# A change to a kernel

A Trainium2 kernel in raw Bass. Each change is traced through the code before it is run; then its result is given, and at the end why.

## The inputs

From the reference program:

~~~python
kernel_name = 'mk_xattn_ffn_d1_seqx_r4_b6be1d'
~~~

The reference program's inputs, by name, type and shape:

~~~text
x: float32 [8, 512, 256]
ctx_1024: float32 [8, 64, 256]
L0_xattn_Wq: float32 [256, 16, 64]
L0_xattn_bq: float32 [16, 64]
L0_xattn_Wk: float32 [256, 16, 64]
L0_xattn_bk: float32 [16, 64]
L0_xattn_Wv: float32 [256, 16, 64]
L0_xattn_bv: float32 [16, 64]
L0_xattn_Wo: float32 [16, 64, 256]
L0_xattn_bo: float32 [256]
L0_ffn_wq: float32 [256, 256]
L0_ffn_wk: float32 [256, 256]
L0_ffn_wv: float32 [256, 256]
L0_ffn_wo: float32 [256, 256]
L0_ffn_w1: float32 [256, 1024]
L0_ffn_w2: float32 [1024, 256]
L0_ffn_w3: float32 [256, 1024]
L0_ffn_attn_norm_w: float32 [256]
L0_ffn_ff_norm_w: float32 [256]
L0_ffn_moe_norm_w: float32 [256]
L0_ffn_router_w: float32 [256, 8]
L0_ffn_ew1: float32 [8, 256, 256]
L0_ffn_ew2: float32 [8, 256, 256]
L0_ffn_ew3: float32 [8, 256, 256]
~~~

## The kernel

This version passes the check below. Parts that the changes do not touch are left out, as marked.

~~~python
from contextlib import ExitStack
import concourse.bass as bass
from concourse import mybir
ALU = mybir.AluOpType
ACT = mybir.ActivationFunctionType
AX = mybir.AxisListType
F32 = mybir.dt.float32
F32R = mybir.dt.float32r
BF16 = mybir.dt.bfloat16
P = 128
B, S, D = 8, 512, 256
T = S // P
KD = D // P
CH, CHD, CK = 16, 64, 64
PAIRS = CH // 2
H, HD = 16, 16
NREP = 6
KREP = NREP * HD
MROWS = 3
G = H // 4
FF = 1024
FB = FF // P
E, EH = 8, 256
EB = EH // P
EPS = 1e-5
REG = S * B + P
MT = 2 * S * B // P + E
EW = (2 * KD + EB) * D
MASKED = -1e30
PBUF = 4
EW_EARLY = 4
Q_PART = (0, 0, 1, 1, 0, 2)
K_PART = (0, 1, 0, 1, 2, 0)
PER = dict(
# ... lines 35 to 37 left out
    pT_ps=8, pT_sb=8, pv_ps=4, xb=1, x1=4, mv2=4, rstd2=4, xn2=4, xT2=2, xn2T=2,
    qk_ps=4, part1=4, rest1=4, part2=4, part3=4, v_ps=4, v_sb=4, lg=4,
    q_out=96, k_out=96, rep_q=96, rep_k=96,
    gmax=1, gexp=1, mask=1, rank_ps=1, slot=1, slot_copy=1, scat=256, dve_step=36, pool_a=5,
    a_ps=44, a_max=44, m_part=3, mT_ps=3, mT_sb=3, m_row=144,
    b_ps=20, b_exp=20, av_ps=4, av_sb=4, avT_ps=4, o_rec=4, o_nrm=4,
    oT_ps=2, oT_sb=2, wo_ps=2, wo_sq=2, wo_ri=1, wo_n=2, h=1, yb=1, hT_ps=2, hT_sb=2, hT_lo=2,
    fu_ps=8, fu_th=8, fu_u=8, fu_g=8, fd_ps=8, fd_sq=1, fd_ri=1, fd_n=1, y=1, y_out=16, pool_f=2,
)
AHEAD = dict(fd_n=1, fd_ps=1, y=1, y_out=16)
def maxima(hp):
    return [("max", hp, t) for t in range(T)]
STEPS = [
# ... lines 51 to 72 left out
def steps_of(attention, net):
    if attention:
        return [s for s in STEPS if net or s[0][0] != "f"]
    return [("f_out_t", G - 1), ("f_o_turn",), ("f_wo",), ("f_o_norm",), ("f_h_turn",)]
def ending():
    order = []
    for m in range(FB + 1):
        if m < FB:
            order += [("fu", m)]
        if m >= 1:
            order += [("fd", m - 1), ("gate", m - 1), ("mix", m - 1), ("mix_sq", m - 1)]
        if m >= 2:
            order += [("mix_y", m - 2)]
    order += [("mix_y", B - 1)]
    return order + [("f_end",), ("f_scale",)]
EARLY = 5 * T
SHIFTS = ((0, 8), (8, 12), (12, 16))
def rep_at(h):
    return h % (H // KD) * KD + h // (H // KD)
def up_banks(b, m):
    return (0, 1) if b is None and m % 2 else (4, 5)
def score_segments(j):
    order = (0, 1, 3, 2) if j % 2 == 0 else (2, 0, 1, 3)
    at = j * 1280
    found = []
    for kb in order:
        n = S - kb * P
        found.append((kb, at, n))
        at += n
    return found
def xattn_ffn(nc, A, out):
    per = PER
    counted = {}
    with ExitStack() as ctx:
        def sb(name, shape, dt=F32):
            return ctx.enter_context(nc.sbuf_tensor(name, shape, dt))
        def sem(name):
            return ctx.enter_context(nc.semaphore(name))
        reps_free = sem("reps_free")
        sems = {n: sem(n) for n in per}
        kv_out = [sem(f"p0_kv_out{i}") for i in range(4)]
        p0 = {n: sem("p0_" + n) for n in ("w_first", "bias_ps", "w_early", "w_mid", "w_late", "norms", "split_hi", "split", "ident", "const", "iota", "tr_ps", "tr_sb", "kv_ps", "kv_sb", "bk")}
        moe = {n: sem("moe_" + n) for n in ("table_step", "table", "ids_off", "ids", "ew_in", "zero", "xs_free", "xT_ps", "xT", "up_ps", "th", "u", "g", "gT_ps", "gT", "dn_ps", "eo")}
        xs_in = [sem(f"xs_in{i}") for i in range(4)]
        ids_in = [sem(f"ids_in{i}") for i in range(4)]
        eo_out = [sem(f"eo_out{i}") for i in range(4)]
        fin = {n: sem("fin_" + n) for n in ("gated", "mix", "sq", "eps", "ri", "scaled", "y", "y_in", "out")}
        got = [sem(f"got{i}") for i in range(PBUF)]
# ... lines 121 to 149 left out
        pad_ids = sb("pad_ids", [P, E + 1], mybir.dt.uint32)
        ids_all = sb("ids_all", [P, 2 * B * T], mybir.dt.uint32)
        zeros = sb("zeros", [P, D])
# ... lines 153 to 156 left out
        def part(a, n):
            return room[:, a:a + n]
# ... lines 159 to 174 left out
        bias_in = part(14336 + 3 * 512, P)[0:3 * PAIRS, :]
        kv_st = part(14336, 2048).rearrange("p (i n) -> p i n", i=4)
        ew = part(0, E * EW)
        base2 = E * EW
        xs = part(base2, 4 * D).rearrange("p (i n) -> p i n", i=4)
        xsT = part(base2 + 1024, 2 * D).rearrange("p (i n) -> p i n", i=2)
        e_th = part(base2 + 1536, 2 * D).rearrange("p (i n) -> p i n", i=2)
        e_uu = part(base2 + 2048, 2 * D).rearrange("p (i n) -> p i n", i=2)
        e_g = part(base2 + 2560, 2 * D).rearrange("p (i n) -> p i n", i=2)
        e_gT = part(base2 + 3072, 2 * D).rearrange("p (i n) -> p i n", i=2)
        eo = part(base2 + 3584, 4 * D).rearrange("p (i n) -> p i n", i=4)
        xin = sb("xin", [P, T, D])
        x1 = sb("x1", [P, T, D])
        xn = sb("xn", [P, T, D])
        yb = sb("yb", [P, T, D])
        xnT = sb("xnT", [P, KD, S])
        xn2T = sb("xn2T", [P, KD, S])
# ... lines 192 to 219 left out
        lg, g_a, g_b, g_c, mask1, mask2, mask, pos = (small[:, i, :, :] for i in range(8))
        g1 = sb("g1", [P, 8, T])
        maskb = sb("maskb", [P, T, E], BF16)
        ahead = sb("ahead", [P, T + 1, E])
        idx_f = sb("idx_f", [P, T, 2])
        idx_u = sb("idx_u", [P, T * 2], mybir.dt.uint32)
        ids_now = sb("ids_now", [P, T * 2], mybir.dt.uint32)
        ids_in_sb = sb("ids_in_sb", [P, 4], mybir.dt.uint32)
        ids_off = sb("ids_off", [P, 4], mybir.dt.uint32)
        ids_u = sb("ids_u", [P, 4], mybir.dt.uint32)
        spare_off = sb("spare_off", [P, MT], mybir.dt.uint32)
# ... lines 231 to 243 left out
        table = sb("table", [P, 2, MT], mybir.dt.uint32)
# ... lines 245 to 247 left out
        pair = part(0, PBUF * 2 * T * D).rearrange("p (i t k d) -> p i t k d", i=PBUF, t=T, k=2)
        mixed = part(8192, PBUF * T * D).rearrange("p (i t d) -> p i t d", i=PBUF, t=T)
        squares_e = part(12288, PBUF * T * D).rearrange("p (i t d) -> p i t d", i=PBUF, t=T)
        y_home = [part(16896 + i * T * D, T * D).rearrange("p (t d) -> p t d", t=T) for i in range(B - 1)]
        ss_e = sb("ss_e", [P, PBUF, T])
        se_e = sb("se_e", [P, PBUF, T])
        ri_e = sb("ri_e", [P, PBUF, T])
        ps = ctx.enter_context(nc.psum_tensor("ps", [P, 8 * 512], F32))
        def bank(i, n=512, at=0):
            return ps[:, i * 512 + at:i * 512 + at + n]
        def internal(name, shape, dt=F32):
            return nc.dram_tensor(name, shape, dt, kind="Internal").ap()
        kt_d = internal("kt_d", (PAIRS, P, B * CK))
        vt_d = internal("vt_d", (PAIRS, P, B * CK))
        parts_d = internal("parts_d", (3, 2, P, KD, S), BF16)
        y_d = internal("y_d", (B, P, T, D))
        xs_d = internal("xs_d", (E * REG + P, D))
        ids_d = internal("ids_d", (E * REG + P, 1), mybir.dt.uint32)
        pair_d = internal("pair_d", (2 * B * S + (E + 1 + MT) * P, D))
        def done(ins, name, n=1):
            counted[name] = counted.get(name, 0) + n
            return ins.then_inc(sems[name], n)
        def need(eng, b, name, k):
            eng.wait_ge(sems[name], b * per[name] + k + AHEAD.get(name, 0))
        def before(eng, b, name):
            if not (isinstance(b, int) and b == 0):
                eng.wait_ge(sems[name], b * per[name] + AHEAD.get(name, 0))
        def carry_wait():
            nc.vector.memset(spare[:, :], 0.0)
        def in_batches(eng, walk, before_last=lambda: None):
            walk(0, None)
            for b in range(1, B):
                walk(b, b - 1)
            before_last()
            walk(None, B - 1)
        def walked(b, c, end=False):
            return ending() if end else steps_of(b is not None, c is not None)
        def in_tiles(eng, walk, peeled=1):
            for q in range(peeled):
                walk(q, q == 0, False)
            with eng.Fori(peeled, MT // 4 - 1, 1) as q:
                walk(q, False, False)
            walk(MT // 4 - 1, False, True)
        x_v = A["x"].rearrange("b (t p) d -> b p t d", p=P)
        o_v = out.rearrange("b (t p) d -> b p t d", p=P)
        def at_batch(v, b):
            return v[b:b + 1, :, :, :].rearrange("a p t d -> p (a t) d") if isinstance(b, int) else v[bass.ds(b, 1), :, :, :].rearrange("a p t d -> p (a t) d")
        def span(b, n):
            return slice(b * n, (b + 1) * n) if isinstance(b, int) else bass.ds(b * n, n)
        block = ctx.enter_context(nc.Block())
        @block.sync
        def _(sp):
            def load_x(b):
                before(sp, b, "xb")
                before(sp, b, "xn1")
                done(sp.dma_start(xin[:, :, :], at_batch(x_v, b)), "x_in", 16)
# ... lines 304 to 306 left out
            for dst, src, name in ((wq_c, "L0_xattn_Wq", "w_first"), (wk_c, "L0_xattn_Wk", "w_early"), (wv_c, "L0_xattn_Wv", "w_early")):
                for k in range(KD):
                    sp.dma_start(dst[:, k, :], A[src].rearrange("m h d -> m (h d)")[k * P:(k + 1) * P, :]).then_inc(p0[name], 16)
            sp.dma_start(wo_c[:, :, :], A["L0_xattn_Wo"].rearrange("h d m -> (h d) m").rearrange("(a p) m -> p a m", p=P)).then_inc(p0["w_mid"], 16)
            sp.dma_start(bo_bc[:, :], A["L0_xattn_bo"].partition_broadcast(P)).then_inc(p0["w_mid"], 16)
# ... lines 312 to 318 left out
            def load_late_weights():
                for dst, src in ((wq, "L0_ffn_wq"), (wk, "L0_ffn_wk")):
                    sp.dma_start(dst[:, :, :], A[src].rearrange("(k p) n -> p k n", p=P)).then_inc(p0["w_late"], 16)
                sp.dma_start(wv[:, :, 0:D], A["L0_ffn_wv"].rearrange("(k p) n -> p k n", p=P)).then_inc(p0["w_late"], 16)
                sp.dma_start(wv[:, :, D:D + E], A["L0_ffn_router_w"].rearrange("(k p) n -> p k n", p=P)).then_inc(p0["w_late"], 16)
                for dst, src in ((wo, "L0_ffn_wo"), (w13_in[0], "L0_ffn_w1"), (w13_in[1], "L0_ffn_w3"), (w2, "L0_ffn_w2")):
                    sp.dma_start(dst[:, :, :], A[src].rearrange("(k p) n -> p k n", p=P)).then_inc(p0["w_late"], 16)
                for dst, src in ((aw_bc, "L0_ffn_attn_norm_w"), (fw_bc, "L0_ffn_ff_norm_w"), (mw_bc, "L0_ffn_moe_norm_w")):
                    sp.dma_start(dst[:, :], A[src].partition_broadcast(P)).then_inc(p0["w_late"], 16)
            def batch(b, c, end=False):
                if b is not None:
                    if c is not None:
                        before(sp, b, "rep_k")
                        sp.sem_inc(reps_free, 1)
                    before(sp, b, "vw_ps")
                    for dst, src in ((k_bd, kt_d), (v_bd, vt_d)):
                        for i in range(2):
                            half = slice(i * CHD, (i + 1) * CHD)
                            done(sp.dma_start(dst[half, :, i * CK:(i + 1) * CK],
                                              src.rearrange("a p n -> p a n")[half, :, span(b, CK)]), "kv_in", 16)
                    if c is not None:
                        load_x(b)
                    else:
                        load_late_weights()
                    for a in range(4):
                        for i, name in enumerate(("part1", "part2", "part3")):
                            need(sp, b, name, a + 1)
                            done(sp.dma_start(parts_d[i, a // 2, :, a % 2, :], parts[i][:, a, :]), ("q_out", "k_out")[a // 2], 16)
                    if c is not None:
                        before(sp, b, "b_ps")
                        sp.sem_inc(reps_free, 1)
                    if c is None:
                        sp.wait_ge(p0["split"], 2)
                    need(sp, b, "k_out", per["k_out"])
                    for j in range(NREP):
                        src = parts_d[K_PART[j], 1, :, :, :].rearrange("(h d) a n -> d h (a n)", d=HD)
                        done(sp.dma_start(k_rep[j:KREP:NREP, :, :].rearrange("d (h a) n -> d h (a n)", a=KD), src), "rep_k", 16)
                    for i, (first_head, end_head) in enumerate(SHIFTS):
                        need(sp, b, "mT_sb", i + 1)
                        if i == 1 and b == B - 1:
                            need(sp, b, "pv_ps", per["pv_ps"])
                            load_experts(range(EW_EARLY))
                        for r in range(MROWS):
                            done(sp.dma_start(q_rep[KREP + r:KREP + r + 1, rep_at(first_head):rep_at(end_head - 1) + 1:KD, :], mT[r * H + first_head:r * H + end_head, i, :]), "m_row", 16)
                if b is not None and c is not None:
                    need(sp, c, "y", 1)
                    done(sp.dma_start(at_batch(y_d, c), yb[:, :, :]), "y_out", 16)
            def tiles(q, is_first, is_last):
                for i in range(4):
                    row = sp.value_load(table[0:1, 1, span(q * 4 + i, 1)], min_val=0, max_val=E * REG)
                    if not is_first:
                        sp.wait_ge(moe["xT_ps"], q * 4 + i - 3)
                        sp.sem_inc(moe["xs_free"], 1)
                    sp.dma_start(xs[:, i, :], xs_d[bass.ds(row, P), :]).then_inc(xs_in[i], 16)
            def load_experts(experts):
                for e in experts:
                    up = ew[:, e * EW:e * EW + 2 * KD * D].rearrange("p (k i n) -> p k i n", k=KD, i=2)
                    down = ew[:, e * EW + 2 * KD * D:(e + 1) * EW].rearrange("p (m n) -> p m n", m=EB)
                    for dst, w in ((up[:, :, 0, :], "L0_ffn_ew1"), (up[:, :, 1, :], "L0_ffn_ew3"), (down, "L0_ffn_ew2")):
                        sp.dma_start(dst, A[w][e, :, :].rearrange("(k p) n -> p k n", p=P)).then_inc(moe["ew_in"], 16)
            def experts_first():
                sp.wait_ge(sems["av_ps"], B * per["av_ps"])
                sp.wait_ge(sems["b_ps"], B * per["b_ps"])
                load_experts(range(EW_EARLY, E))
                sp.wait_ge(moe["table"], 2)
                for e in range(E):
                    row = sp.value_load(zero_row[0:1, e:e + 1], min_val=0, max_val=E * REG - P)
                    sp.dma_start(xs_d[bass.ds(row, P), :], zeros[:, :]).then_inc(moe["zero"], 16)
                    sp.dma_start(ids_d[bass.ds(row, P), :], pad_ids[:, e:e + 1]).then_inc(moe["zero"], 16)
                sp.dma_start(xs_d[E * REG:, :], zeros[:, :]).then_inc(moe["zero"], 16)
                sp.dma_start(ids_d[E * REG:, :], pad_ids[:, E:E + 1]).then_inc(moe["zero"], 16)
                sp.wait_ge(moe["zero"], 16 * 2 * (E + 1))
                sp.wait_ge(sems["scat"], B * per["scat"])
                tiles(0, True, False)
            in_batches(sp, batch, experts_first)
            sp.wait_ge(sems["y_out"], (B - 1) * per["y_out"] + AHEAD["y_out"])
            for q in range(1, B):
                tiles(q, False, False)
                sp.dma_start(y_home[q - 1], at_batch(y_d, q - 1)).then_inc(fin["y_in"], 16)
            with sp.Fori(B, MT // 4, 1) as q:
                tiles(q, False, False)
            sp.wait_ge(moe["dn_ps"], MT)
            for i in range(4):
                sp.wait_ge(eo_out[i], 16 * (MT // 4))
            pairs_v = pair_d[0:2 * B * S, :].rearrange("(b t p k) d -> b p t (k d)", b=B, t=T, k=2)
            def load_pair(n):
                sp.dma_start(pair[:, n % PBUF, :, :, :].rearrange("p t k d -> p t (k d)"), at_batch(pairs_v, n)).then_inc(got[n % PBUF], 16)
            def send_out(n):
                sp.wait_ge(fin["y"], n + 1)
                sp.dma_start(at_batch(o_v, n), y_home[n]).then_inc(fin["out"], 16)
            for n in range(PBUF):
                load_pair(n)
# ... lines 411 to 423 left out
        def _(pool):
# ... lines 425 to 453 left out
            g.memset(ones_b[:, :], 1.0).then_inc(p0["iota"], 1)
            g.memset(zeros[:, :], 0.0).then_inc(p0["iota"], 1)
            g.memset(ahead[:, 0, :], 0.0).then_inc(p0["iota"], 1)
            at = 0
# ... lines 458 to 462 left out
            def carry_wait():
                g.tensor_tensor(spare_p[:, :], neg_half[:, 0:1], neg_half[:, 0:1], ALU.mult)
            def batch(b, c, end=False):
                steps = {"pool_a": 0, "pool_f": 1 if end else 0}
                def rsqrt(n, dst, src, over, name, count, ve):
                    k, w = steps[count], src.shape[-1]
                    steps[count] += 1
                    done(g.tensor_tensor(ve[:, k, 0:w], src, eps[:, over, 0:w], ALU.add), count)
                    need(pool, n, count, k + 1)
                    done(g.tensor_tensor(dst, ve[:, k, 0:w], neg_half[:, 0:w], ALU.pow), name)
                def crossed(t):
                    need(pool, b, "mv2", t + 1)
                    rsqrt(b, rs2[:, t:t + 1], mv2[:, t, 1:2], 0, "rstd2", "pool_a", ve_a)
                for step in walked(b, c, end):
# ... lines 477 to 506 left out
                    elif step[0] == "slots":
                        need(pool, b, "slot", 1)
                        carry_wait()
                        for t in range(T):
                            for k in range(2):
                                done(g.indirect_dma_start(xs_d, bass.IndirectOffsetOnAxis(idx_u[:, 2 * t + k:2 * t + k + 1], 0),
                                                          xn[:, t, :], None), "scat", 16)
                                done(g.indirect_dma_start(ids_d, bass.IndirectOffsetOnAxis(idx_u[:, 2 * t + k:2 * t + k + 1], 0),
                                                          ids_now[:, 2 * t + k:2 * t + k + 1], None), "scat", 16)
                    elif step[0] == "f_end":
                        need(pool, c, "fd_sq", 1)
                        rsqrt(c, ri[:, 1, :], ss[:, 1, :], 1, "fd_ri", "pool_f", ve_f)
# ... lines 519 to 529 left out
            def tiles(q, is_first, is_last):
                for i in range(4):
                    t = q * 4 + i
                    g.tensor_copy(ids_off[:, i:i + 1], spare_off[:, span(t, 1)]).then_inc(moe["ids_off"], 1)
                    pool.wait_ge(moe["ids_off"], t + 1)
                    pool.wait_ge(ids_in[i], q * 16 + 16)
                    g.tensor_tensor(ids_u[:, i:i + 1], ids_in_sb[:, i:i + 1], ids_off[:, i:i + 1], ALU.add).then_inc(moe["ids"], 1)
                    pool.wait_ge(moe["ids"], t + 1)
                    pool.wait_ge(moe["eo"], t + 1)
                    carry_wait()
                    g.indirect_dma_start(pair_d, bass.IndirectOffsetOnAxis(ids_u[:, i:i + 1], 0), eo[:, i, :], None).then_inc(eo_out[i], 16)
            pool.wait_ge(moe["table"], 3)
            in_tiles(pool, tiles)
            for i in range(4):
                pool.wait_ge(eo_out[i], 16 * (MT // 4))
            batch(None, B - 1, end=True)
        @block.tensor
        def _(pe):
# ... lines 548 to 572 left out
            def v_at(kb, h):
                return (kb * H + h) * (HD + 1)
            def batch(b, c, end=False):
                def turn(n, src, banks, waits, name):
                    for t2 in range(2):
                        for w, count in waits(t2):
                            need(pe, n, w, count)
                        for k in range(KD):
                            for t in (2 * t2, 2 * t2 + 1):
                                last = tr(bank(banks[t2], P, (k * 2 + t % 2) * P), src[:, t, k * P:(k + 1) * P], ident[:, :])
                        done(last, name)
                def out_t(n, grp):
                    need(pe, n, "av_sb", grp + 1)
                    if grp:
                        need(pe, n, "o_nrm", grp)
                    if grp < 2:
                        need(pe, n, "mT_sb", grp + 2)
                    for t in range(T):
                        last = tr(bank(5, P, t * P), av[:, t * P:(t + 1) * P], ident[:, :])
                    done(last, "avT_ps")
# ... lines 593 to 789 left out
            def tiles(q, is_first, is_last):
                def turn_x(t, i):
                    pe.wait_ge(xs_in[i % 4], (q + i // 4) * 16 + 16)
                    if not (is_first and i < 2):
                        pe.wait_ge(moe["xT"], t - 1)
                    for k in range(KD):
                        last = tr(bank(i % 2, P, k * P), xs[:, i % 4, k * P:(k + 1) * P], ident[:, :])
                    last.then_inc(moe["xT_ps"], 1)
                def up(t, i):
                    at = pe.value_load(table[0:1, 0, span(t, 1)], min_val=0, max_val=(E - 1) * EW)
                    pe.wait_ge(moe["xT"], t + 1)
                    if not (is_first and i < 2):
                        pe.wait_ge(moe["g"], t - 1)
                    for k in range(KD):
                        last = mm(bank(2 + i % 2), xsT[:, i % 2, k * P:(k + 1) * P], ew[:, bass.ds(at + k * 2 * D, 2 * D)], start=(k == 0), stop=(k == KD - 1))
                    last.then_inc(moe["up_ps"], 1)
                def turn_g(t, i):
                    pe.wait_ge(moe["g"], t + 1)
                    if not (is_first and i < 2):
                        pe.wait_ge(moe["gT"], t - 1)
                    for k in range(EB):
                        last = tr(bank(4 + i % 2, P, k * P), e_g[:, i % 2, k * P:(k + 1) * P], ident[:, :])
                    last.then_inc(moe["gT_ps"], 1)
                def down(t, i):
                    at = pe.value_load(table[0:1, 0, span(t, 1)], min_val=0, max_val=(E - 1) * EW)
                    pe.wait_ge(moe["gT"], t + 1)
                    if not (is_first and i < 2):
                        pe.wait_ge(moe["eo"], t - 1)
                    for m in range(EB):
                        last = mm(bank(6 + i % 2, D), e_gT[:, i % 2, m * P:(m + 1) * P], ew[:, bass.ds(at + KD * 2 * D + m * D, D)], start=(m == 0), stop=(m == EB - 1))
                    last.then_inc(moe["dn_ps"], 1)
                if is_first:
                    turn_x(0, 0)
                for i in range(4):
                    t = q * 4 + i
                    up(t, i)
                    if is_first and i == 2:
                        pe.wait_ge(sems["hT_lo"], B * per["hT_lo"])
                    if not (is_first and i == 0):
                        turn_g(t - 1, (i - 1) % 4 + (0 if i else 8))
                    if not (is_last and i == 3):
                        turn_x(t + 1, i + 1)
                    if not (is_first and i < 2):
                        down(t - 2, (i - 2) % 4 + (0 if i > 1 else 8))
                if is_last:
                    turn_g(t, 3)
                    down(t - 1, 2)
                    down(t, 3)
# ... lines 838 to 840 left out
        def _(act):
            fn = nc.scalar.activation
            for i in range(6):
                act.wait_ge(p0["tr_ps"], i + 1)
                src = bank(i)
                if i < 2:
                    fn(ctxT[:, i, :], src, ACT.Copy).then_inc(p0["tr_sb"], 1)
                else:
                    k, a0 = (i - 2) // 2, (i - 2) % 2 * 4
                    fn(wqT[:, a0:a0 + 4, k * P:(k + 1) * P], src.rearrange("p (a n) -> p a n", a=4), ACT.Copy).then_inc(p0["tr_sb"], 1)
            for i in range(2 * PAIRS):
                act.wait_ge(p0["kv_ps"], i + 1)
# ... lines 853 to 856 left out
                if i % 2 == 0:
                    fn(kv_st[:, i % 4, :], bank(6 + i % 2), ACT.Identity, bias=bk[:, i // 2:i // 2 + 1], scale=CHD ** -0.5).then_inc(p0["kv_sb"], 1)
                else:
                    fn(kv_st[:, i % 4, :], bank(6 + i % 2), ACT.Identity, bias=bv[:, i // 2:i // 2 + 1]).then_inc(p0["kv_sb"], 1)
            act.wait_ge(p0["kv_sb"], 16)
            def batch(b, c, end=False):
                def spread(n, dst, banks, src_name, name):
                    for t2 in range(2):
                        need(act, n, src_name, t2 + 1)
                        done(fn(dst[:, :, t2 * 2 * P:(t2 + 1) * 2 * P], bank(banks[t2]).rearrange("p (k n) -> p k n", k=KD), ACT.Copy), name)
                for step in walked(b, c, end):
# ... lines 868 to 898 left out
                    elif kind == "qk":
# ... lines 900 to 906 left out
                        if c is None:
                            act.wait_ge(p0["w_late"], 16 * 11)
                            for w, src in zip((w1, w3), w13_in):
                                fn(w[:, 0, :, :], src, ACT.Copy).then_inc(p0["split_hi"], 1)
                        need(act, b, "rest1", 4)
                        done(fn(parts[1][:, 3, :], rest[:, 1, :], ACT.Copy), "part2")
                    elif kind == "v":
                        for t in range(T):
                            need(act, b, "lg", t + 1)
                            done(fn(v_heads[:, t, :, 0:HD], bank(t, D).rearrange("p (h d) -> p h d", h=H), ACT.Copy), "v_sb")
                    elif kind == "route":
# ... lines 918 to 927 left out
                    elif kind == "score":
                        grp, u = step[1:]
                        n = grp * 5 + u
                        need(act, b, "b_ps", n + 1)
                        if u == 0 and grp >= 2:
                            need(act, b, "av_ps", grp - 1)
                        done(fn(prob[:, grp % 2, u * 1024:(u + 1) * 1024], ps[:, n % 2 * 1024:n % 2 * 1024 + 1024], ACT.Exp), "b_exp")
                    elif kind == "value":
                        grp = step[1]
                        need(act, b, "av_ps", grp + 1)
                        if grp:
                            need(act, b, "avT_ps", grp)
                        done(fn(av[:, :], bank(4), ACT.Copy), "av_sb")
                    elif kind == "f_o_turn":
                        spread(c, oT, (6, 7), "oT_ps", "oT_sb")
                    elif kind == "f_wo":
                        for i in range(2):
# ... lines 945 to 979 left out
            def tiles(q, is_first, is_last):
                def x_out(t, i):
                    act.wait_ge(moe["xT_ps"], t + 1)
                    if not (is_first and i < 2):
                        act.wait_ge(moe["up_ps"], t - 1)
                    fn(xsT[:, i % 2, :], bank(i % 2, D), ACT.Copy).then_inc(moe["xT"], 1)
                def eo_copy(t, i, sent):
                    if sent is not None:
                        act.wait_ge(eo_out[i], sent * 16)
                    row = act.value_load(table[0:1, 1, span(t, 1)], min_val=0, max_val=E * REG)
                    act.dma_start(ids_in_sb[:, i:i + 1], ids_d[bass.ds(row, P), :]).then_inc(ids_in[i], 16)
                    act.wait_ge(moe["dn_ps"], t + 1)
                    fn(eo[:, i, :], bank(6 + i % 2, D), ACT.Copy).then_inc(moe["eo"], 1)
                if is_first:
                    x_out(0, 0)
                for i in range(4):
                    t = q * 4 + i
                    act.wait_ge(moe["up_ps"], t + 1)
                    if not (is_first and i < 2):
                        act.wait_ge(moe["u"], t - 1)
                    fn(e_th[:, i % 2, :], bank(2 + i % 2, D), ACT.Tanh, scale=0.5).then_inc(moe["th"], 1)
                    if not (is_last and i == 3):
                        x_out(t + 1, i + 1)
                    if i >= 2:
                        eo_copy(t - 2, i - 2, None if is_first else q)
                    elif not is_first:
                        eo_copy(t - 2, i + 2, None if isinstance(q, int) and q == 1 else q - 1)
                if is_last:
                    eo_copy(t - 1, 2, q)
                    eo_copy(t, 3, q)
            act.wait_ge(moe["zero"], 16 * 2 * (E + 1))
            act.wait_ge(sems["scat"], B * per["scat"])
            in_tiles(act, tiles, 2)
            batch(None, B - 1, end=True)
        @block.vector
        def _(dve):
            v = nc.vector
            dve.wait_ge(p0["bias_ps"], 1)
            for i, (dst, scale) in enumerate(((bq, 1.0), (bk, CHD ** -0.5), (bv, 1.0))):
                v.tensor_scalar(dst[:, :], bank(7, PAIRS, i * PAIRS), scale, None, ALU.mult).then_inc(p0["bk"], 1)
            dve.wait_ge(p0["bk"], 3)
            dve.wait_ge(p0["const"], 9)
            dve.wait_ge(p0["iota"], 9)
            at = 0
            for dst, n, scale in ((e_less, E, 1.0), (e_row, E, REG / 4), (tile_at, S * B // P, 1.0), (tile_no, MT, 1.0),
                                  (pad_ids, E + 1, 1.0), (ids_all, 2 * B * T, 1.0)):
                v.tensor_scalar(dst[:, :], iotas[:, at:at + n], scale, None, ALU.mult).then_inc(p0["const"], 1)
                at += n
            dve.wait_ge(p0["const"], 15)
            n_link = [0]
            def chain(ins):
                n_link[0] += 1
                ins.then_inc(moe["table_step"], 1)
                dve.wait_ge(moe["table_step"], n_link[0])
            def make_table():
                dve.wait_ge(sems["slot"], B)
                counts = ahead[:, 0, :]
                v.tensor_tensor(n_tiles[:, :], counts, e_row[:, :], ALU.add).then_inc(moe["table_step"], 1)
                n_link[0] += 1
                dve.wait_ge(moe["table_step"], n_link[0])
                v.tensor_copy(zero_row[:, :], n_tiles[:, :]).then_inc(moe["table"], 1)
                dve.wait_ge(moe["table"], 1)
                chain(v.tensor_tensor(cmp_j[:, :, :], counts.unsqueeze(2).to_broadcast([P, E, S * B // P]),
                                      tile_at[:, :].unsqueeze(1).to_broadcast([P, E, S * B // P]), ALU.is_gt))
# ... lines 1044 to 1064 left out
                chain(v.tensor_tensor(row, row, start, ALU.mult))
                v.tensor_scalar(table[:, 1, :], row, float(E * REG), None, ALU.add).then_inc(moe["table"], 1)
                chain(v.tensor_scalar(start, tile_no[:, :], total, None, ALU.is_ge))
                chain(v.tensor_tensor(start, start, tile_no[:, :], ALU.mult))
                v.tensor_scalar(spare_off[:, :], start, float(P), None, ALU.mult).then_inc(moe["table"], 1)
            def batch(b, c, end=False):
                links = [0]
                def link(ins):
                    links[0] += 1
                    done(ins, "dve_step")
                    need(dve, b, "dve_step", links[0])
                def per_tile(x):
                    return x.unsqueeze(2).to_broadcast([P, T, E])
                def per_expert(x):
                    return x.unsqueeze(1).to_broadcast([P, T, E])
                def out_t(n, grp):
                    need(dve, n, "avT_ps", grp + 1)
                    t4 = bank(5).rearrange("p (t j c) -> p t j c", t=T, j=4)
                    done(v.reciprocal(orec[:, :, :], t4[:, :, :, HD]), "o_rec")
                    need(dve, n, "o_rec", grp + 1)
                    done(v.tensor_tensor(o_tok[:, :, grp * 64:(grp + 1) * 64].rearrange("p t (j d) -> p t j d", j=4), t4[:, :, :, 0:HD],
                                         orec[:, :, :].unsqueeze(3).to_broadcast([P, T, 4, HD]), ALU.mult), "o_nrm")
                def normed(t):
                    need(dve, b, "rstd2", t + 1)
                    if t == 0 and c is not None:
                        need(dve, c, "hT_ps", 2)
                        need(dve, c, "yb", 1)
                    done(v.tensor_scalar(xn[:, t, :], x1[:, t, :], mv2[:, t, 0:1], rs2[:, t:t + 1], ALU.subtract, ALU.mult), "xn2")
                for step in walked(b, c, end):
# ... lines 1094 to 1179 left out
                        done(v.tensor_tensor(g_a, lg, per_tile(g1[:, 0, :]), ALU.subtract), "gmax")
# ... lines 1181 to 1192 left out
                        done(v.tensor_tensor(maskb[:, :, :], mask1, mask2, ALU.add), "mask")
                        done(v.tensor_copy(gate_all[:, span(b, 2 * T)], gate_b[:, :, :].rearrange("p t k -> p (t k)")), "slot_copy")
                    elif kind == "slots":
# ... lines 1196 to 1204 left out
                        before(dve, b, "scat")
                        link(v.tensor_copy(idx_u[:, :], idx_f[:, :, :].rearrange("p t k -> p (t k)")))
                        link(v.tensor_copy(ahead[:, 0, :], ahead[:, T, :]))
                        done(v.tensor_copy(ids_now[:, :], ids_all[:, span(b, 2 * T)]), "slot")
                    elif kind == "max":
                        hp, t = step[1:]
                        nmax = hp * T + t
# ... lines 1212 to 1215 left out
                            done(v.tensor_reduce(nm[:, t, 2 * hp:2 * hp + 2], pair_ps, AX.X, ALU.max, negate=True), "a_max")
# ... lines 1217 to 1219 left out
                                done(v.tensor_reduce(nm[:, t, 2 * hp + i:2 * hp + i + 1], bank(6 + i, (t + 1) * P), AX.X, ALU.max, negate=True), "a_max")
# ... lines 1221 to 1272 left out
                    elif kind == "mix_y":
# ... lines 1274 to 1281 left out
                        if n < B - 1:
                            v.tensor_tensor(y_home[n], y_home[n], mixed[:, n % PBUF, :, :], ALU.add).then_inc(fin["y"], 1)
                        else:
                            need(dve, c, "yb", 1)
# ... lines 1286 to 1303 left out
            def tiles(q, is_first, is_last):
                def g_out(t, i):
                    dve.wait_ge(moe["gT_ps"], t + 1)
                    if not (is_first and i < 2):
                        dve.wait_ge(moe["dn_ps"], t - 1)
                    v.tensor_copy(e_gT[:, i % 2, :], bank(4 + i % 2, D)).then_inc(moe["gT"], 1)
                for i in range(4):
                    t = q * 4 + i
                    if not (is_first and i == 0):
                        g_out(t - 1, (i - 1) % 4 + (0 if i else 8))
                    dve.wait_ge(moe["th"], t + 1)
                    v.scalar_tensor_tensor(e_uu[:, i % 2, :], e_th[:, i % 2, :], 1.0, bank(2 + i % 2, D), ALU.add, ALU.mult).then_inc(moe["u"], 1)
                    dve.wait_ge(moe["u"], t + 1)
                    if not (is_first and i < 2):
                        dve.wait_ge(moe["gT_ps"], t - 1)
                    v.scalar_tensor_tensor(e_g[:, i % 2, :], e_uu[:, i % 2, :], 0.5, bank(2 + i % 2, D, D), ALU.mult, ALU.mult).then_inc(moe["g"], 1)
                if is_last:
                    g_out(t, 3)
# ... lines 1322 to 1326 left out
_INS = ['x', 'ctx_1024', 'L0_xattn_Wq', 'L0_xattn_bq', 'L0_xattn_Wk', 'L0_xattn_bk', 'L0_xattn_Wv', 'L0_xattn_bv',
# ... lines 1328 to 1330 left out
def kernel(**inputs):
# ... lines 1332 to 1336 left out
    for name in _INS:
        a = np.ascontiguousarray(inputs[name])
        arrays[f"in_{name}"] = a
        args[name] = nc.dram_tensor(f"in_{name}", a.shape, mybir.dt.from_np(a.dtype), kind="ExternalInput").ap()
    out = nc.dram_tensor("out_x", (B, S, D), F32, kind="ExternalOutput").ap()
# ... lines 1342 to 1345 left out
~~~

## The check

Each version is built for the chip and then run in the instruction-level simulator with its race detector on. The run must end, and the outputs must be finite and agree with the reference within bounds. A version can fail by a data race, a semaphore race, a deadlock, NaN or inf, wrong values, a read of memory that it has not written, or a refusal by the build. The simulator fills memory that was never written with NaN and refuses most reads of bytes that still belong to an earlier tile.

## Change 1, to the kernel above

~~~diff
--- before.py
+++ after.py
@@ -24,6 +24,7 @@
 EB = EH // P
 EPS = 1e-5
 REG = S * B + P
+XW = D + 4
 MT = 2 * S * B // P + E
 EW = (2 * KD + EB) * D
 MASKED = -1e30
@@ -38,7 +39,7 @@
     pT_ps=8, pT_sb=8, pv_ps=4, xb=1, x1=4, mv2=4, rstd2=4, xn2=4, xT2=2, xn2T=2,
     qk_ps=4, part1=4, rest1=4, part2=4, part3=4, v_ps=4, v_sb=4, lg=4,
     q_out=96, k_out=96, rep_q=96, rep_k=96,
-    gmax=1, gexp=1, mask=1, rank_ps=1, slot=1, slot_copy=1, scat=256, dve_step=36, pool_a=5,
+    gmax=1, gexp=1, mask=1, rank_ps=1, slot=1, xk=1, slot_copy=1, scat=128, dve_step=37, pool_a=5,
     a_ps=44, a_max=44, m_part=3, mT_ps=3, mT_sb=3, m_row=144,
     b_ps=20, b_exp=20, av_ps=4, av_sb=4, avT_ps=4, o_rec=4, o_nrm=4,
     oT_ps=2, oT_sb=2, wo_ps=2, wo_sq=2, wo_ri=1, wo_n=2, h=1, yb=1, hT_ps=2, hT_sb=2, hT_lo=2,
@@ -114,7 +115,6 @@
         p0 = {n: sem("p0_" + n) for n in ("w_first", "bias_ps", "w_early", "w_mid", "w_late", "norms", "split_hi", "split", "ident", "const", "iota", "tr_ps", "tr_sb", "kv_ps", "kv_sb", "bk")}
         moe = {n: sem("moe_" + n) for n in ("table_step", "table", "ids_off", "ids", "ew_in", "zero", "xs_free", "xT_ps", "xT", "up_ps", "th", "u", "g", "gT_ps", "gT", "dn_ps", "eo")}
         xs_in = [sem(f"xs_in{i}") for i in range(4)]
-        ids_in = [sem(f"ids_in{i}") for i in range(4)]
         eo_out = [sem(f"eo_out{i}") for i in range(4)]
         fin = {n: sem("fin_" + n) for n in ("gated", "mix", "sq", "eps", "ri", "scaled", "y", "y_in", "out")}
         got = [sem(f"got{i}") for i in range(PBUF)]
@@ -175,8 +175,8 @@
         bias_in = part(14336 + 3 * 512, P)[0:3 * PAIRS, :]
         kv_st = part(14336, 2048).rearrange("p (i n) -> p i n", i=4)
         ew = part(0, E * EW)
-        base2 = E * EW
-        xs = part(base2, 4 * D).rearrange("p (i n) -> p i n", i=4)
+        base2 = E * EW + 16
+        xs = part(base2 - 16, 4 * XW).rearrange("p (i n) -> p i n", i=4)
         xsT = part(base2 + 1024, 2 * D).rearrange("p (i n) -> p i n", i=2)
         e_th = part(base2 + 1536, 2 * D).rearrange("p (i n) -> p i n", i=2)
         e_uu = part(base2 + 2048, 2 * D).rearrange("p (i n) -> p i n", i=2)
@@ -185,7 +185,9 @@
         eo = part(base2 + 3584, 4 * D).rearrange("p (i n) -> p i n", i=4)
         xin = sb("xin", [P, T, D])
         x1 = sb("x1", [P, T, D])
-        xn = sb("xn", [P, T, D])
+        xn_id = sb("xn_id", [P, T, XW])
+        xn = xn_id[:, :, 0:D]
+        xk_id = part(11264, T * XW).rearrange("p (t w) -> p t w", t=T)
         yb = sb("yb", [P, T, D])
         xnT = sb("xnT", [P, KD, S])
         xn2T = sb("xn2T", [P, KD, S])
@@ -223,8 +225,6 @@
         ahead = sb("ahead", [P, T + 1, E])
         idx_f = sb("idx_f", [P, T, 2])
         idx_u = sb("idx_u", [P, T * 2], mybir.dt.uint32)
-        ids_now = sb("ids_now", [P, T * 2], mybir.dt.uint32)
-        ids_in_sb = sb("ids_in_sb", [P, 4], mybir.dt.uint32)
         ids_off = sb("ids_off", [P, 4], mybir.dt.uint32)
         ids_u = sb("ids_u", [P, 4], mybir.dt.uint32)
         spare_off = sb("spare_off", [P, MT], mybir.dt.uint32)
@@ -248,7 +248,7 @@
         pair = part(0, PBUF * 2 * T * D).rearrange("p (i t k d) -> p i t k d", i=PBUF, t=T, k=2)
         mixed = part(8192, PBUF * T * D).rearrange("p (i t d) -> p i t d", i=PBUF, t=T)
         squares_e = part(12288, PBUF * T * D).rearrange("p (i t d) -> p i t d", i=PBUF, t=T)
-        y_home = [part(16896 + i * T * D, T * D).rearrange("p (t d) -> p t d", t=T) for i in range(B - 1)]
+        y_home = [part(16912 + i * T * D, T * D).rearrange("p (t d) -> p t d", t=T) for i in range(B - 1)]
         ss_e = sb("ss_e", [P, PBUF, T])
         se_e = sb("se_e", [P, PBUF, T])
         ri_e = sb("ri_e", [P, PBUF, T])
@@ -261,8 +261,7 @@
         vt_d = internal("vt_d", (PAIRS, P, B * CK))
         parts_d = internal("parts_d", (3, 2, P, KD, S), BF16)
         y_d = internal("y_d", (B, P, T, D))
-        xs_d = internal("xs_d", (E * REG + P, D))
-        ids_d = internal("ids_d", (E * REG + P, 1), mybir.dt.uint32)
+        xs_d = internal("xs_d", (E * REG + P, XW))
         pair_d = internal("pair_d", (2 * B * S + (E + 1 + MT) * P, D))
         def done(ins, name, n=1):
             counted[name] = counted.get(name, 0) + n
@@ -294,6 +293,12 @@
             return v[b:b + 1, :, :, :].rearrange("a p t d -> p (a t) d") if isinstance(b, int) else v[bass.ds(b, 1), :, :, :].rearrange("a p t d -> p (a t) d")
         def span(b, n):
             return slice(b * n, (b + 1) * n) if isinstance(b, int) else bass.ds(b * n, n)
+        def load_experts(queue, experts):
+            for e in experts:
+                up = ew[:, e * EW:e * EW + 2 * KD * D].rearrange("p (k i n) -> p k i n", k=KD, i=2)
+                down = ew[:, e * EW + 2 * KD * D:(e + 1) * EW].rearrange("p (m n) -> p m n", m=EB)
+                for dst, w in ((up[:, :, 0, :], "L0_ffn_ew1"), (up[:, :, 1, :], "L0_ffn_ew3"), (down, "L0_ffn_ew2")):
+                    queue.dma_start(dst, A[w][e, :, :].rearrange("(k p) n -> p k n", p=P)).then_inc(moe["ew_in"], 16)
         block = ctx.enter_context(nc.Block())
         @block.sync
         def _(sp):
@@ -355,11 +360,11 @@
                         done(sp.dma_start(k_rep[j:KREP:NREP, :, :].rearrange("d (h a) n -> d h (a n)", a=KD), src), "rep_k", 16)
                     for i, (first_head, end_head) in enumerate(SHIFTS):
                         need(sp, b, "mT_sb", i + 1)
-                        if i == 1 and b == B - 1:
-                            need(sp, b, "pv_ps", per["pv_ps"])
-                            load_experts(range(EW_EARLY))
                         for r in range(MROWS):
                             done(sp.dma_start(q_rep[KREP + r:KREP + r + 1, rep_at(first_head):rep_at(end_head - 1) + 1:KD, :], mT[r * H + first_head:r * H + end_head, i, :]), "m_row", 16)
+                    if b == B - 1:
+                        need(sp, b, "pv_ps", per["pv_ps"])
+                        load_experts(sp, range(EW_EARLY))
                 if b is not None and c is not None:
                     need(sp, c, "y", 1)
                     done(sp.dma_start(at_batch(y_d, c), yb[:, :, :]), "y_out", 16)
@@ -368,25 +373,19 @@
                     row = sp.value_load(table[0:1, 1, span(q * 4 + i, 1)], min_val=0, max_val=E * REG)
                     if not is_first:
                         sp.wait_ge(moe["xT_ps"], q * 4 + i - 3)
+                        sp.wait_ge(moe["ids"], q * 4 + i - 3)
                         sp.sem_inc(moe["xs_free"], 1)
-                    sp.dma_start(xs[:, i, :], xs_d[bass.ds(row, P), :]).then_inc(xs_in[i], 16)
-            def load_experts(experts):
-                for e in experts:
-                    up = ew[:, e * EW:e * EW + 2 * KD * D].rearrange("p (k i n) -> p k i n", k=KD, i=2)
-                    down = ew[:, e * EW + 2 * KD * D:(e + 1) * EW].rearrange("p (m n) -> p m n", m=EB)
-                    for dst, w in ((up[:, :, 0, :], "L0_ffn_ew1"), (up[:, :, 1, :], "L0_ffn_ew3"), (down, "L0_ffn_ew2")):
-                        sp.dma_start(dst, A[w][e, :, :].rearrange("(k p) n -> p k n", p=P)).then_inc(moe["ew_in"], 16)
+                    sp.dma_start(xs[:, i, 0:D + 1], xs_d[bass.ds(row, P), 0:D + 1]).then_inc(xs_in[i], 16)
             def experts_first():
                 sp.wait_ge(sems["av_ps"], B * per["av_ps"])
                 sp.wait_ge(sems["b_ps"], B * per["b_ps"])
-                load_experts(range(EW_EARLY, E))
                 sp.wait_ge(moe["table"], 2)
                 for e in range(E):
                     row = sp.value_load(zero_row[0:1, e:e + 1], min_val=0, max_val=E * REG - P)
-                    sp.dma_start(xs_d[bass.ds(row, P), :], zeros[:, :]).then_inc(moe["zero"], 16)
-                    sp.dma_start(ids_d[bass.ds(row, P), :], pad_ids[:, e:e + 1]).then_inc(moe["zero"], 16)
-                sp.dma_start(xs_d[E * REG:, :], zeros[:, :]).then_inc(moe["zero"], 16)
-                sp.dma_start(ids_d[E * REG:, :], pad_ids[:, E:E + 1]).then_inc(moe["zero"], 16)
+                    sp.dma_start(xs_d[bass.ds(row, P), 0:D], zeros[:, :]).then_inc(moe["zero"], 16)
+                    sp.dma_start(xs_d[bass.ds(row, P), D:D + 1], pad_ids[:, e:e + 1].bitcast(F32), allow_slow_non_contiguous=True).then_inc(moe["zero"], 16)
+                sp.dma_start(xs_d[E * REG:, 0:D], zeros[:, :]).then_inc(moe["zero"], 16)
+                sp.dma_start(xs_d[E * REG:, D:D + 1], pad_ids[:, E:E + 1].bitcast(F32), allow_slow_non_contiguous=True).then_inc(moe["zero"], 16)
                 sp.wait_ge(moe["zero"], 16 * 2 * (E + 1))
                 sp.wait_ge(sems["scat"], B * per["scat"])
                 tiles(0, True, False)
@@ -509,10 +508,9 @@
                         carry_wait()
                         for t in range(T):
                             for k in range(2):
+                                need(pool, b, "a_max", 1 * (2 * t + k) + 1)
                                 done(g.indirect_dma_start(xs_d, bass.IndirectOffsetOnAxis(idx_u[:, 2 * t + k:2 * t + k + 1], 0),
-                                                          xn[:, t, :], None), "scat", 16)
-                                done(g.indirect_dma_start(ids_d, bass.IndirectOffsetOnAxis(idx_u[:, 2 * t + k:2 * t + k + 1], 0),
-                                                          ids_now[:, 2 * t + k:2 * t + k + 1], None), "scat", 16)
+                                                          (xn_id, xk_id)[k][:, t, 0:D + 1], None), "scat", 16)
                     elif step[0] == "f_end":
                         need(pool, c, "fd_sq", 1)
                         rsqrt(c, ri[:, 1, :], ss[:, 1, :], 1, "fd_ri", "pool_f", ve_f)
@@ -532,8 +530,8 @@
                     t = q * 4 + i
                     g.tensor_copy(ids_off[:, i:i + 1], spare_off[:, span(t, 1)]).then_inc(moe["ids_off"], 1)
                     pool.wait_ge(moe["ids_off"], t + 1)
-                    pool.wait_ge(ids_in[i], q * 16 + 16)
-                    g.tensor_tensor(ids_u[:, i:i + 1], ids_in_sb[:, i:i + 1], ids_off[:, i:i + 1], ALU.add).then_inc(moe["ids"], 1)
+                    pool.wait_ge(xs_in[i], q * 16 + 16)
+                    g.tensor_tensor(ids_u[:, i:i + 1], xs[:, i, D:D + 1].bitcast(mybir.dt.uint32), ids_off[:, i:i + 1], ALU.add).then_inc(moe["ids"], 1)
                     pool.wait_ge(moe["ids"], t + 1)
                     pool.wait_ge(moe["eo"], t + 1)
                     carry_wait()
@@ -911,6 +909,10 @@
                         need(act, b, "rest1", 4)
                         done(fn(parts[1][:, 3, :], rest[:, 1, :], ACT.Copy), "part2")
                     elif kind == "v":
+                        need(act, b, "xn2", T)
+                        need(act, b, "pT_ps", 2 * T)
+                        before(act, b, "scat")
+                        done(fn(xk_id[:, :, 0:D], xn, ACT.Copy), "xk")
                         for t in range(T):
                             need(act, b, "lg", t + 1)
                             done(fn(v_heads[:, t, :, 0:HD], bank(t, D).rearrange("p (h d) -> p h d", h=H), ACT.Copy), "v_sb")
@@ -929,6 +931,8 @@
                         grp, u = step[1:]
                         n = grp * 5 + u
                         need(act, b, "b_ps", n + 1)
+                        if u == 0 and grp == 1:
+                            need(act, b, "scat", per["scat"])
                         if u == 0 and grp >= 2:
                             need(act, b, "av_ps", grp - 1)
                         done(fn(prob[:, grp % 2, u * 1024:(u + 1) * 1024], ps[:, n % 2 * 1024:n % 2 * 1024 + 1024], ACT.Exp), "b_exp")
@@ -938,6 +942,9 @@
                         if grp:
                             need(act, b, "avT_ps", grp)
                         done(fn(av[:, :], bank(4), ACT.Copy), "av_sb")
+                        if b == B - 1 and grp == G - 1:
+                            act.wait_ge(sems["b_ps"], B * per["b_ps"])
+                            load_experts(act, range(EW_EARLY, E))
                     elif kind == "f_o_turn":
                         spread(c, oT, (6, 7), "oT_ps", "oT_sb")
                     elif kind == "f_wo":
@@ -986,8 +993,6 @@
                 def eo_copy(t, i, sent):
                     if sent is not None:
                         act.wait_ge(eo_out[i], sent * 16)
-                    row = act.value_load(table[0:1, 1, span(t, 1)], min_val=0, max_val=E * REG)
-                    act.dma_start(ids_in_sb[:, i:i + 1], ids_d[bass.ds(row, P), :]).then_inc(ids_in[i], 16)
                     act.wait_ge(moe["dn_ps"], t + 1)
                     fn(eo[:, i, :], bank(6 + i % 2, D), ACT.Copy).then_inc(moe["eo"], 1)
                 if is_first:
@@ -1007,8 +1012,6 @@
                 if is_last:
                     eo_copy(t - 1, 2, q)
                     eo_copy(t, 3, q)
-            act.wait_ge(moe["zero"], 16 * 2 * (E + 1))
-            act.wait_ge(sems["scat"], B * per["scat"])
             in_tiles(act, tiles, 2)
             batch(None, B - 1, end=True)
         @block.vector
@@ -1205,7 +1208,10 @@
                         before(dve, b, "scat")
                         link(v.tensor_copy(idx_u[:, :], idx_f[:, :, :].rearrange("p t k -> p (t k)")))
                         link(v.tensor_copy(ahead[:, 0, :], ahead[:, T, :]))
-                        done(v.tensor_copy(ids_now[:, :], ids_all[:, span(b, 2 * T)]), "slot")
+                        ids_b = ids_all[:, span(b, 2 * T)].rearrange("p (t k) -> p t k", k=2)
+                        link(v.tensor_copy(xn_id[:, :, D:D + 1].bitcast(mybir.dt.uint32), ids_b[:, :, 0:1]))
+                        need(dve, b, "xk", 1)
+                        done(v.tensor_copy(xk_id[:, :, D:D + 1].bitcast(mybir.dt.uint32), ids_b[:, :, 1:2]), "slot")
                     elif kind == "max":
                         hp, t = step[1:]
                         nmax = hp * T + t
~~~

### Trace

1. The hunks in order.
 - `XW = D + 4` is 260. `scat` goes from 256 to 128, `dve_step` from 36 to 37, and `xk=1` is new.
 - The semaphores `ids_in` are dropped.
 - `base2` becomes 12304, with `xs` at 12288 of width 4*260.
 - `xn` becomes a view of `xn_id`, and `xk_id` is placed in `room` at 11264.
 - `ids_now`, `ids_in_sb` and `ids_d` go. `y_home` moves to 16912, and `xs_d` rows become 260 wide.
 - `load_experts` takes a queue. The early load moves after the `m_row` loop, and the late load moves to ACT at the last `value`.
 - SP tiles wait `ids` and load 257 columns. Padding writes columns 0:D and D.
 - Pool scatters are paced by `a_max` and take 257 columns from `xn_id` or `xk_id`. Pool tiles read ids from `xs`.
 - ACT copies `xn` to `xk_id` at `v`, and waits `scat` at score group 1. Its `ids_in` loads and two waits go.
 - DVE writes the two id columns in `slots`.

2. Layout. EW = (4+2)*256 = 1536, so `ew` fills 0..12288. `xs` fills 12288..13328, and base2+1024 = 13328 is the start of `xsT`. `e_th` is at 13840, `e_uu` at 14352, `e_g` at 14864, `e_gT` at 15376, and `eo` fills 15888..16912. `y_home` starts at 16912, so these abut without overlap. The last `y_home` ends at 16912+7*1024 = 24080, against 24064 before. The size of `room` is in omitted lines and cannot be checked. Standalone SBUF tensors grow by 64 bytes for `xn_id` and lose 48 for the id tiles.

3. Counts. Each batch issues T*2 = 8 scatters of 16, which is 128 = `scat`. `slots` gains one `link`, so `dve_step` rises from 36 to 37. `slot` is still incremented once, now by the `xk_id` id write. `xk` is incremented once per batch. Padding issues two DMAs for each of E+1 = 9 regions, so `16 * 2 * (E + 1)` = 288 still holds.

4. Does the ACT write of `xk_id` at 11264..12304 hit a live tenant? The definition of `prob` is omitted. The early/late expert split at 6144 and the new `scat` wait at `grp == 1` fit prob half 1 beginning at 6144+5120 = 11264. If so, for batch 1 the last PE reads of that half belong to group 3 of batch 0. ACT already passed `need(act, b, "av_ps", grp + 1)` for that group, in its own program order. The previous scatters are covered by `before(act, b, "scat")`. The new `need(act, b, "pT_ps", 2 * T)` covers the PE transposes of first-attention data. Other tenants are in omitted lines.

5. Does ACT read `xn` complete and stable? `need(act, b, "xn2", T)` awaits all four `normed` writes. DVE waits `xk` before `slot`, and Pool waits `slot` before scattering. A later overwrite that waits `scat` is therefore behind the copy. The direct guard on the h write is omitted.

6. Id columns. `xn_id[:, :, D:D+1]` is written after `before(dve, b, "scat")`, so the old scatter has finished reading. It is a `link`, hence complete before the next DVE instruction. The `xk_id` column follows `need(dve, b, "xk", 1)`, inheriting ACT's ordering, and its completion is `slot`. Both sides are uint32 with small ids, below the 2^24 limit that the Trainium skill gives for exact VectorE integers. Columns D+1..D+3 stay unwritten, but the scatter reads 0:D+1 and the tile load reads 0:D+1. No NaN columns are read.

7. Does Pool pacing create a cycle? For t=0,k=0 Pool needs `a_max` 1, and for t=3,k=1 it needs 8 of 44. DVE produces those in `max` steps after its own `slots`. The producers need `a_ps` and the replicated q and k. No printed line on that path waits for the current batch's `scat`. ACT waits the full 128 only at score group 1, and the maxima do not need that exponential. A c-side Pool step lying between `slots` and the eighth maximum could matter, but the list `STEPS` is partly left out. No printed edge closes a cycle.

8. Does score group 1 overwrite `xk_id` too early? ACT waits `need(act, b, "scat", per["scat"])` at u=0 of group 1, so all eight source reads have completed. Group 3 reuses the same half later in ACT order. This closes.

9. Expert loads. Experts 4..7 cover 6144..12288, including most of `xk_id`. At b=7, grp=3, ACT has waited `av_ps` 32 in total, then `b_ps` 160, and passed `scat` of batch 7 at group 1. So `prob` readers and scatter readers are finished. The early load of 0..6144 still waits `pv_ps`. `ew_in` now gets increments from two queues, in total 16*3*8 = 384 as before. PE's wait on it is omitted; a full-total wait is indifferent to the queue.

10. Tile ring. SP slot i at t=q*4+i waits `xT_ps` and `ids` at t-3, meaning tile t-4 has been both transposed and added. At t=4 that is 1, at t=20 it is 17, and at the last tile (71, since MT = 64+8) it is 68. Both waiters on `xs_in[i]` have therefore passed before its next increment, so no wait can be met by a foreign 16. Does it stall? `ids` of t-4 lies behind Pool's `eo` of t-5, which needs `down(t-5)`. PE runs that at iteration t-3, and `turn_x(t)` runs at t-1. There is no cycle.

11. Removed ACT waits and loads. `zero` and `scat` guarded ACT's read of `ids_d`, which no longer exists. SP still waits both before `tiles(0, True, False)`, and its `xs` load now brings the id. Its `av_ps` and `b_ps` waits still protect 12288 upward from `prob` readers. The reuse by `squares_e` follows `eo_out`; each of those follows Pool's id add.

12. Legality. The Pool add has all operands uint32 in SBUF, the exact form the Trainium skill gives for GPSIMD. All bitcasts keep four bytes per element. Column-D padding writes are one element per row and carry `allow_slow_non_contiguous=True`. The scatter names the whole `xs_d` (rows of 260) with a 257-wide source. The row stride is then 260 and 257 values move, if the builder takes its count from the source; printed code does not settle that. The padding and tile loads use `bass.ds(row, P)` on the same 260 stride, so rows agree.

13. Weighing. No fault follows from the printed lines. The riskiest new access is `xk_id` under `prob`, closed by the `scat` wait before group 1 and by ACT's earlier `av_ps` wait. Remaining doubt lies in the 257-against-260 scatter, the size of `room`, and the omitted order of `STEPS`. The forecast is that the version passes.

Verdict before the run: it passes the check (chance of passing: 72 in 100).

### Result

The version failed with a data race.

~~~text
RaceCondition: Single-core race (core 0)
WRITE(ids_u) without proper synchronization with prior op READ(ids_u) that updates eo_out0 to 16, but this WRITE only waited on eo_out0 >= 0.
Prior Instruction I-2197 :  PL DMACopy out=[dt.float32@pair_d_set:[[256, 18560], [1, 256]]] in=[dt.float32@room_set+15888:[[24576, 128], [1, 256]], dt.uint32@ids_u_set:[[4, 128], [1, 1]], R[Pool_last_index_2195]] queue=qPoolDynamic mode=Copy oob_is_err=True cce_op=AluOpType.bypass single_packet=False ant_dge_precooked=False  update:S[eo_out0]+=16
Current Instruction I-2248 :  PL TensorTensor wait:S[xs_in0]>=R[Pool_tmp_2245] out=[dt.uint32@ids_u_set:[[4, 128], [1, 1]]] in=[dt.uint32@room_set+12544:[[24576, 128], [1, 1]], dt.uint32@ids_off_set:[[4, 128], [1, 1]]] op=AluOpType.add  update:S[moe_ids]++1
~~~

## Trying a fix

In Pool's `tiles`, the scatter of slot 0 (I-2197) reads its offsets from `ids_u` and raises `eo_out0` to 16. Four tiles later the add I-2248 rewrites that column, having waited on `xs_in0` but on no count of `eo_out0`. Before the change the add waited on `ids_in[i]`, raised by a load that ACT issued in `eo_copy` only after `act.wait_ge(eo_out[i], sent * 16)`, so the old scatter was finished. The hunk that replaces `ids_in[i]` by `xs_in[i]` removes that chain: SP's `xs` load waits on `xT_ps` and `ids`, neither of which follows the scatter's completion. Pool's `moe["eo"]` wait comes after the add. The repair can put `eo_out[i] >= 16 * q` before the add. Pool is the place, since it holds the overwrite; `ids_off` is already covered by `moe["ids"]`, and `eo` by ACT's wait.

~~~diff
--- before.py
+++ after.py
@@ -531,4 +531,6 @@
                     g.tensor_copy(ids_off[:, i:i + 1], spare_off[:, span(t, 1)]).then_inc(moe["ids_off"], 1)
                     pool.wait_ge(moe["ids_off"], t + 1)
+                    if not is_first:
+                        pool.wait_ge(eo_out[i], q * 16)
                     pool.wait_ge(xs_in[i], q * 16 + 16)
                     g.tensor_tensor(ids_u[:, i:i + 1], xs[:, i, D:D + 1].bitcast(mybir.dt.uint32), ids_off[:, i:i + 1], ALU.add).then_inc(moe["ids"], 1)
~~~

Before tile 4q+i, slot i has issued exactly q scatters, so `q * 16` is reachable and means that all of them landed. The next increment of `eo_out[i]` is issued by Pool after this wait, so no foreign count can meet it. The scatter waited for is already issued, so no cycle arises. `room` is 24576 wide in the message, which holds 24080. The remaining risk is a later fault hidden by this one, in the last tiles or the ending. Chance of passing: 88 in 100.

The patched version passed the check.

The run confirms that the message is gone and that no other fault shows in this check; it was not run on a chip. The patch cures the fault, and the merged `xs` row stays. It adds an order: SP's load for tile t+4 waits for the add of tile t, so it now also follows the scatter of t-4. Moving `pool.wait_ge(moe["eo"], t + 1)` before the add should also serve, through ACT's earlier `eo_out` wait.

## Why change 1 failed

The deciding rule is the message's: an overwrite of a DMA's offset column needs that DMA's completion. Before the change, ACT's wait on `eo_out[i]`, placed ahead of its id load, supplied this order. The Trainium skill's DMA page says that data has landed only at the full count. The printed lines and the run do not show when the scatter reads its offsets, so harm on a chip is unclear.

The trace in hindsight. Step 11 stopped short. It said, truly, that the removed waits guarded "ACT's read of `ids_d`, which no longer exists". It listed `zero` and `scat`, but not the order that the deleted `ids_in` load carried to Pool's add. Step 10 tested `xs_in`, `xT_ps` and `ids` for the `xs` ring alone and never asked who still reads `ids_u[:, i:i + 1]` from tile t-4.

Running tile 4 on Pool shows it: the waits just before the write are `ids_off` 5 and `xs_in[0]` 32, and neither implies `eo_out[0]` 16. The wait on `eo` 5 stands after the add. So step 13's "No fault follows from the printed lines" is false: the printed Pool, SP and ACT lines were enough to find this one, and the riskiest access was not `xk_id`.

Step 2's doubt about `room` is settled by the message: its partition step is 24576 elements, above the 24080 that `y_home` reaches. Step 12's doubt about the 257-wide scatter and step 7's about the order of `STEPS` brought no fault in the run of the patched version.

To carry over. When a load and its semaphore are removed, list the waits that its issuing engine passed before it. For each buffer that the old consumer then wrote, here `ids_u`, check that the replacement semaphore, or another wait before the write, still implies the previous reader's completion.
